# A change to a kernel

A Trainium2 kernel in Tile for eight cores. Each change is traced through the code before it is run; then its result is given, and at the end why.

## The reference

~~~python
import numpy as np
import jax
import jax.numpy as jnp
def _softmax(x, axis=-1):
    return jax.nn.softmax(x, axis=axis)
def _gelu(x):
    return jax.nn.gelu(x, approximate=True)
def _silu(x):
    return jax.nn.silu(x)
def _sigmoid(x):
    return jax.nn.sigmoid(x)
def _layernorm(x, axis=-1, eps=1e-05):
    m = jnp.mean(x, axis=axis, keepdims=True)
    v = jnp.var(x, axis=axis, keepdims=True)
    return (x - m) / jnp.sqrt(v + eps)
def _scatter_add(tgt, idx, src, axis=0):
    return tgt.at[idx].add(src)
def _segment_sum(src, seg, n):
    return jax.ops.segment_sum(src, seg, n)
kernel_name = 'mk_adaln_d1_jaxref_r4_884b7f'
def setup_float32(seed: int=0):
    np.random.seed(seed)
    _w = jnp.asarray
    def _L0_attn_setup():
        import jax, jax.numpy as jnp
        import numpy as np
        B, S, E = (2, 512, 512)
        H, KVH, D = (32, 8, 64)
        ROPE_THETA = 10000.0
        def apply_rope(t, pos):
            d = t.shape[-1]
            half = d // 2
            inv_freq = 1.0 / ROPE_THETA ** (jnp.arange(half, dtype=jnp.float32) / half)
            ang = pos[:, None].astype(jnp.float32) * inv_freq[None, :]
            cos = jnp.cos(ang)[None, None]
            sin = jnp.sin(ang)[None, None]
            t1, t2 = (t[..., :half], t[..., half:])
            return jnp.concatenate([t1 * cos - t2 * sin, t1 * sin + t2 * cos], axis=-1).astype(t.dtype)
        key = jax.random.key(0)
        ks = jax.random.split(key, 5)
        sc = 1.0 / np.sqrt(E)
        return {'x': jax.random.normal(ks[0], (B, S, E), jnp.float32), 'Wq': jax.random.normal(ks[1], (E, H * D), jnp.float32) * sc, 'Wk': jax.random.normal(ks[2], (E, KVH * D), jnp.float32) * sc, 'Wv': jax.random.normal(ks[3], (E, KVH * D), jnp.float32) * sc, 'Wo': jax.random.normal(ks[4], (H * D, E), jnp.float32) * sc}
    _L0_attn_in = _L0_attn_setup()
    def _L0_ffn_setup():
        import jax, jax.numpy as jnp
        import numpy as np
        GROUP_SIZE = 64
        def ternary_quant(w_fp32, g=GROUP_SIZE):
            w = w_fp32.astype(jnp.bfloat16)
            w_g = w.reshape(-1, g)
            scale = jnp.clip(jnp.mean(jnp.abs(w_g), axis=-1, keepdims=True), 1e-08, None)
            q = jnp.clip(jnp.round(w_g / scale), -1, 1)
            w_hat = (q * scale).reshape(w.shape)
            return w + jax.lax.stop_gradient(w_hat - w)
        def rms_norm(x):
            eps = jnp.finfo(x.dtype).eps.astype(jnp.float32)
            xf = x.astype(jnp.float32)
            inv = jax.lax.rsqrt(jnp.mean(xf * xf, axis=-1, keepdims=True) + eps)
            return (xf * inv).astype(x.dtype)
        key = jax.random.key(0)
        k1, k2, k3 = jax.random.split(key, 3)
        B, S, D = (2, 512, 512)
        H = 4 * D
        x = jax.random.normal(k1, (B, S, D), dtype=jnp.float32).astype(jnp.bfloat16)
        w_gate_up = jax.random.normal(k2, (2 * H, D), dtype=jnp.float32) * 0.02
        w_proj = jax.random.normal(k3, (D, H), dtype=jnp.float32) * 0.02
        return {'x': x, 'w_gate_up': w_gate_up, 'w_proj': w_proj}
    _L0_ffn_in = _L0_ffn_setup()
    _L0_c = _w((lambda *s: np.random.randn(*s).astype(np.float32) * 0.05)(2, 512))
    _L0_wmod = _w((lambda *s: np.random.randn(*s).astype(np.float32) * 0.05)(512, 6 * 512) * 512 ** (-0.5))
    _d = {'L0_attn_x': _L0_attn_in['x'], 'L0_attn_Wq': _L0_attn_in['Wq'], 'L0_attn_Wk': _L0_attn_in['Wk'], 'L0_attn_Wv': _L0_attn_in['Wv'], 'L0_attn_Wo': _L0_attn_in['Wo'], 'L0_ffn_w_gate_up': _L0_ffn_in['w_gate_up'], 'L0_ffn_w_proj': _L0_ffn_in['w_proj'], 'L0_c': _L0_c, 'L0_wmod': _L0_wmod}
    _x0 = _d['L0_attn_x']
    _d['L0_attn_x'] = jax.random.normal(jax.random.fold_in(jax.random.key(0), 1), (2, 1024, 512), dtype=_x0.dtype)
    del _x0
    return _d
def reference_float32(L0_attn_x, L0_attn_Wq, L0_attn_Wk, L0_attn_Wv, L0_attn_Wo, L0_ffn_w_gate_up, L0_ffn_w_proj, L0_c, L0_wmod):
    def _L0_attn_ref(x, Wq, Wk, Wv, Wo):
        import jax, jax.numpy as jnp
        import numpy as np
        B, S, E = (2, 512, 512)
        H, KVH, D = (32, 8, 64)
        ROPE_THETA = 10000.0
        def apply_rope(t, pos):
            d = t.shape[-1]
            half = d // 2
            inv_freq = 1.0 / ROPE_THETA ** (jnp.arange(half, dtype=jnp.float32) / half)
            ang = pos[:, None].astype(jnp.float32) * inv_freq[None, :]
            cos = jnp.cos(ang)[None, None]
            sin = jnp.sin(ang)[None, None]
            t1, t2 = (t[..., :half], t[..., half:])
            return jnp.concatenate([t1 * cos - t2 * sin, t1 * sin + t2 * cos], axis=-1).astype(t.dtype)
        b, s, _ = x.shape
        g = H // KVH
        q = (x @ Wq).reshape(b, s, H, D).transpose(0, 2, 1, 3)
        k = (x @ Wk).reshape(b, s, KVH, D).transpose(0, 2, 1, 3)
        v = (x @ Wv).reshape(b, s, KVH, D).transpose(0, 2, 1, 3)
        pos = jnp.arange(s)
        q = apply_rope(q, pos)
        k = apply_rope(k, pos)
        k = jnp.repeat(k, g, axis=1)
        v = jnp.repeat(v, g, axis=1)
        scores = jnp.einsum('bhqd,bhkd->bhqk', q, k) / jnp.sqrt(jnp.float32(D))
        causal = jnp.tril(jnp.ones((s, s), dtype=bool))
        scores = jnp.where(causal[None, None], scores, jnp.finfo(x.dtype).min)
        attn = jax.nn.softmax(scores, axis=-1)
        out = jnp.einsum('bhqk,bhkd->bhqd', attn, v)
        out = out.transpose(0, 2, 1, 3).reshape(b, s, H * D)
        return out @ Wo
    def _L0_ffn_ref(x, w_gate_up, w_proj):
        import jax, jax.numpy as jnp
        import numpy as np
        GROUP_SIZE = 64
        def ternary_quant(w_fp32, g=GROUP_SIZE):
            w = w_fp32.astype(jnp.bfloat16)
            w_g = w.reshape(-1, g)
            scale = jnp.clip(jnp.mean(jnp.abs(w_g), axis=-1, keepdims=True), 1e-08, None)
            q = jnp.clip(jnp.round(w_g / scale), -1, 1)
            w_hat = (q * scale).reshape(w.shape)
            return w + jax.lax.stop_gradient(w_hat - w)
        def rms_norm(x):
            eps = jnp.finfo(x.dtype).eps.astype(jnp.float32)
            xf = x.astype(jnp.float32)
            inv = jax.lax.rsqrt(jnp.mean(xf * xf, axis=-1, keepdims=True) + eps)
            return (xf * inv).astype(x.dtype)
        wq_gu = ternary_quant(w_gate_up)
        gu = jnp.einsum('bsd,hd->bsh', x, wq_gu)
        gate, up = jnp.split(gu, 2, axis=-1)
        h = jax.nn.silu(gate) * up
        hn = rms_norm(h)
        wq_p = ternary_quant(w_proj)
        return jnp.einsum('bsh,dh->bsd', hn, wq_p)
    x = L0_attn_x
    mod = (_silu(L0_c) @ L0_wmod).reshape(L0_c.shape[0], 6, 1, -1)
    sa, ca, ga, sb, cb, gb = (mod[:, 0], mod[:, 1], mod[:, 2], mod[:, 3], mod[:, 4], mod[:, 5])
    ga = (2 * (ga >= 0) - 1) * jnp.maximum(jnp.abs(ga), 0.25)
    gb = (2 * (gb >= 0) - 1) * jnp.maximum(jnp.abs(gb), 0.25)
    h = _layernorm(x, axis=-1) * (1 + ca) + sa
    x = x + ga * _L0_attn_ref(h, L0_attn_Wq, L0_attn_Wk, L0_attn_Wv, L0_attn_Wo)
    h = _layernorm(x, axis=-1) * (1 + cb) + sb
    x = x + gb * _L0_ffn_ref(h, L0_ffn_w_gate_up, L0_ffn_w_proj)
    return x
_drawn_inputs = setup_float32
def setup_float32(seed=0):
    import zlib
    import numpy as np
    out = dict(_drawn_inputs(seed))
    spreads = {}
    factors = {}
    for name, (base, spread) in spreads.items():
        noise = np.random.default_rng([zlib.crc32(name.encode()), seed]).standard_normal(out[name].shape)
        drawn = base * np.exp(spread * noise) if base else spread * noise
        out[name] = jnp.asarray(drawn.astype(out[name].dtype))
    for name, factor in factors.items():
        out[name] = (out[name] * factor).astype(out[name].dtype)
    return out
def setup_inputs():
    return {k: jnp.asarray(v).astype(jnp.bfloat16) for k, v in setup_float32(0).items()}
def reference(**inputs):
    out = reference_float32(**{k: v.astype(jnp.float32) for k, v in inputs.items()})
    return jax.tree.map(lambda v: v.astype(jnp.bfloat16), out)
~~~

## The kernel

This version passes the check below. Parts that the changes do not touch are left out, as marked.

~~~python
import ml_dtypes
import numpy as np
import concourse.bass as bass
import concourse.tile as tile
from concourse import mybir
BF = mybir.dt.bfloat16
F32 = mybir.dt.float32
AF = mybir.ActivationFunctionType
ALU = mybir.AluOpType
AX = mybir.AxisListType
EIGHT = ("core_a", "core_b", "hbm")
GROUPS = [list(range(8))]
S = 1024
# ... lines 14 to 23 left out
def _tables():
    half = 32
# ... lines 26 to 36 left out
class Steps:
# ... lines 38 to 40 left out
    def later(self, delay, fn):
        self.due.append((self.now + delay, fn))
    def tick(self):
        self.now += 1
        run = [f for t, f in self.due if t <= self.now]
        self.due = [(t, f) for t, f in self.due if t > self.now]
        for f in run:
            f()
    def drain(self):
        while self.due:
            self.tick()
def kernel(tc, ins, outs):
    nc = tc.nc
    x, wq, wk, wv, wo = (ins["L0_attn_" + n] for n in ("x", "Wq", "Wk", "Wv", "Wo"))
# ... lines 55 to 59 left out
    V, A, G, T = nc.vector, nc.scalar, nc.gpsimd, nc.tensor
    SYNC = mybir.DependencyInfo(mybir.DependencyClass.Sync, mybir.DependencyReason.DATA)
    st = Steps()
    later = st.later
    with (
# ... lines 65 to 74 stand in the diff
            return cp.tile(shape, dt, name=name)
        xs = [ctile([128, 512], BF, f"xs{b}") for b in range(2)]
        cst = ctile([128, 256], BF, "cst")
        c8 = ctile([8, 128], BF, "c8")
        wqkv = ctile([128, 4, 448], BF, "wqkv")
        rope = ctile([128, 2, S], BF, "rope")
        wo_sb = ctile([128, 16, 512], BF, "wo_sb")
        zmine = [ctile([128, 512], BF, f"zm{b}") for b in range(2)]
        zall = [ctile([128, 8, 512], BF, f"za{b}") for b in range(2)]
        mmine = ctile([128, 12], BF, "mmine")
        mall = ctile([128, 8, 12], BF, "mall")
        wg_a = ctile([128, 8, 4, 512], BF, "wg_a")
        wp_a = ctile([128, 8, 2, 512], BF, "wp_a")
        ot = [ctile([128, 8, 256], BF, f"ot{b}") for b in range(2)]
# ... lines 89 to 97 stand in the diff
        ident, perm = cst[:, 0:128], cst[:, 128:256]
        early_cm = tc.sbuf_pool(name="early", bufs=1)
        ep = early_cm.__enter__()
        wm = ep.tile([128, 4, 384], BF, name="wm")
        wg_in = ep.tile([128, 4, 512], BF, name="wg_in")
# ... lines 103 to 109 stand in the diff
        ):
            sem = iter(cc.sems)
            def exchange(dst, src, **pat):
                s_ = next(sem)
                inc = cc.remote_dma_broadcast_einops(dst, src, remote_sem=s_, **pat)
                return cc.wait_inc(s_, inc, acquire=[dst])
            nc.sync.dma_start(out=xs[0][:], in_=x[0])
# ... lines 117 to 119 left out
            nc.scalar.dma_start(out=wg_in[:], in_=wgu[:, :].rearrange("(t p) d -> p t d", p=128))
            nc.sync.dma_start(out=xs[1][:], in_=x[1])
            nc.sync.dma_start(out=wqkv[:, :, 0:256], in_=wq[:, :].rearrange("(k p) n -> p k n", p=128))
            nc.scalar.dma_start(out=wqkv[:, :, 256:320], in_=wk[:, :].rearrange("(k p) n -> p k n", p=128))
            nc.scalar.dma_start(out=wqkv[:, :, 384:448], in_=wv[:, :].rearrange("(k p) n -> p k n", p=128))
# ... lines 125 to 136 stand in the diff
                    T.matmul(w_[:], lhsT=zero[:, 0:128], rhs=zero[:], start=True, stop=True)
            def rstd(var_ap, mul, eps, name):
                ve = wp.tile([128, 1], F32, name="ve_" + name, tag="ve")
                V.tensor_scalar(out=ve[:], in0=var_ap, scalar1=mul, scalar2=eps, op0=ALU.mult, op1=ALU.add)
                rs = wp.tile([128, 1], F32, name="rs_" + name, tag="rs")
                G.tensor_tensor(out=rs[:], in0=ve[:], in1=neghalf[:], op=ALU.pow)
                return rs
            def ln_stats(src, name):
                s6 = wp.tile([128, 6], F32, name="st_" + name, tag="st")
                V.bn_stats(out=s6[:], in_=src)
# ... lines 147 to 149 left out
            def ln_apply(src, dst, mv, rs):
                return V.tensor_scalar(out=dst, in0=src, scalar1=mv[:, 0:1], scalar2=rs[:], op0=ALU.subtract, op1=ALU.mult)
            def transpose4(src_chunks):
                pt = gbank(BF, (128, 4, 128))
                for i, s_ in enumerate(src_chunks):
                    T.transpose(pt[:, i, :], s_, ident)
                return pt
            v3 = lambda a: a.rearrange("p (g e) -> p g e", e=64)
            def quant(src, n, name):
                ng = n // 64
                sc = wp.tile([128, 4 * ng], F32, name="sc" + name, tag="sc")
# ... lines 161 to 183 stand in the diff
            zt = [wp.tile([128, 512], BF, name=f"z{b}", tag="z") for b in range(2)]
            warm(8)
            m0 = ln_stats(xs[0][:], "a0")
            ln_apply(xs[0][:], zt[0][:], *m0)
            cps = ps_o.tile([128, 8], BF, name="cps", tag="o")
            T.transpose(cps[:], c8[:], ident[0:8, 0:8])
            pt = transpose4([zt[0][:, i * 128:(i + 1) * 128] for i in range(4)])
            ct = ctile([128, 8], BF, "ct")
            V.tensor_copy(ct[:], cps[:])
            cth = ctile([128, 8], F32, "cth")
            A.activation(cth[:], ct[:], AF.Tanh, scale=0.5)
            V.tensor_copy(zmine[0][:], pt[:].rearrange("p a b -> p (a b)"))
            exchange(zall[0][:], zmine[0][:], repeat="R p f -> S p R f")
            cs1 = ctile([128, 8], F32, "cs1")
            V.scalar_tensor_tensor(out=cs1[:], in0=cth[:], scalar=1.0, in1=ct[:], op0=ALU.add, op1=ALU.mult)
            csil = ctile([128, 2, 4], BF, "csil")
            V.tensor_scalar(out=csil[:].rearrange("p b k -> p (b k)"), in0=cs1[:], scalar1=0.5, scalar2=None, op0=ALU.mult)
            mps = ps_o.tile([128, 3, 2], F32, name="mps", tag="o")
            for i in range(3):
                for k in range(4):
                    T.matmul(mps[:, i, :], lhsT=wm[:, k, i * 128:(i + 1) * 128], rhs=csil[:, :, k], start=(k == 0), stop=(k == 3))
            mflat = mps[:].rearrange("p a b -> p (a b)")
            V.tensor_copy(mmine[:, 0:6], mflat)
# ... lines 207 to 227 stand in the diff
            cap = ctile([128, 4, 2], F32, "cap")
            V.tensor_scalar(out=cap[:], in0=mod[:, 4:8, :], scalar1=1.0, scalar2=None, op0=ALU.add)
            def scale_w(b):
                for k in range(4):
                    if k % 2:
                        A.activation(wb[b][:, k, :], wqkv[:, k, :], AF.Copy, scale=cap[:, k, b:b + 1])
# ... lines 234 to 239 stand in the diff
                    T.matmul(bps[:, m, :], lhsT=wqkv[:, k, m * 128:(m + 1) * 128], rhs=sab[:, k, :], start=(k == 0), stop=(k == 3))
            qb = ctile([128, 3, 2], F32, "qb")
            V.tensor_copy(qb[:], bps[:])
            bvp = ps_o.tile([1, 2, 64], F32, name="bvp", tag="o")
            for b in range(2):
                for k in range(4):
                    T.matmul(bvp[:, b, :], lhsT=sab[:, k, b:b + 1], rhs=wqkv[:, k, 384:448], start=(k == 0), stop=(k == 3))
            bv = ctile([1, 2, 64], BF, "bv")
            V.tensor_copy(bv[:], bvp[:])
            cbp = ctile([128, 4, 2], F32, "cbp")
            gate = ctile([128, 2, 4, 2], F32, "gate")
            def gates():
                V.tensor_scalar(out=cbp[:], in0=mod[:, 16:20, :], scalar1=1.0, scalar2=None, op0=ALU.add)
                for gi, base in ((0, 8), (1, 20)):
                    src = mod[:, base:base + 4, :]
# ... lines 255 to 262 left out
            def gate_rows(b, gi):
                dg = wp.tile([128, 4, 128], BF, name="dg", tag="dg")
                for k in range(4):
                    V.tensor_scalar(out=dg[:, k, :], in0=ident, scalar1=gate[:, gi, k, b:b + 1], scalar2=None, op0=ALU.mult)
                def mm():
                    gp = gbank()
                    T.matmul(gp[:], lhsT=ones[:], rhs=dg[:].rearrange("p a b -> p (a b)"), start=True, stop=True)
                    later(1, lambda: A.copy(gbc[:, b, gi, :], gp[:]))
                later(1, mm)
            def qkv_atoms(b, half, on_act):
                za = zall[b]
                r0 = half * 4
                ts = slice(half * 512, half * 512 + 512)
                def qk(m):
                    pp = gbank()
                    for k in range(4):
                        T.matmul(pp[:], lhsT=wb[b][:, k, m * 128:(m + 1) * 128], rhs=za[:, r0:r0 + 4, k * 128:(k + 1) * 128],
                                 start=(k == 0), stop=(k == 3))
                    qs = wp.tile([128, 512], BF, name="qs", tag="qs")
                    t1 = wp.tile([128, 512], BF, name="t1", tag="t1")
                    t2 = wp.tile([128, 512], BF, name="t2", tag="t2")
                    def evac():
                        if on_act:
                            A.activation(qs[:], pp[:], AF.Identity, bias=qb[:, m, b:b + 1])
                        else:
                            V.tensor_scalar(out=qs[:], in0=pp[:], scalar1=qb[:, m, b:b + 1], scalar2=None, op0=ALU.add)
                        later(1, rot)
                    def rot():
                        pr = gbank()
                        T.matmul(pr[:], lhsT=perm, rhs=qs[:], start=True, stop=True)
# ... lines 293 to 303 stand in the diff
                    for j in range(4):
# ... lines 305 to 311 stand in the diff
            t22 = ctile([128, 2, 512], BF, "t22")
            def qkv_all(b):
                za = zall[b]
                def proj(m):
                    pp = ps_s.tile([128, 2, 512], F32, name="pp", tag="s")
                    for k in range(4):
                        for hf in range(2):
                            T.matmul(pp[:, hf, :], lhsT=wb[b][:, k, m * 128:(m + 1) * 128],
                                     rhs=za[:, 4 * hf:4 * hf + 4, k * 128:(k + 1) * 128], start=(k == 0), stop=(k == 3))
                    qs = wp.tile([128, 2, 512], BF, name="qs2", tag="qs2")
                    A.activation(qs[:], pp[:], AF.Identity, bias=qb[:, m, b:b + 1])
                    return qs
                def rot(m, qs):
                    t1 = t12
                    V.tensor_tensor(out=t1[:], in0=qs[:], in1=rope[:, 0, :].rearrange("p (a s) -> p a s", a=2), op=ALU.mult)
                    t2 = t22
                    for hf in range(2):
# ... lines 329 to 362 stand in the diff
                def mm(j0):
                    if j0 == 0:
                        F["wop"] = gbank()
                    for j in range(j0, j0 + 4):
                        T.matmul(F["wop"][:], lhsT=at[b][:, j // 2, (j % 2) * 128:(j % 2) * 128 + 128], rhs=wo_sb[:, j, :],
                                 start=(j == 0), stop=(j == 15))
                    if j0 == 12:
                        later(1, ln2)
                def ln2():
                    x1 = F["x1"] = lp.tile([128, 512], F32, name=f"x1{b}")
                    V.tensor_tensor(out=x1[:], in0=F["wop"][:], in1=gbc[:, b, 0, :], op=ALU.mult)
                    V.tensor_tensor(out=x1[:], in0=x1[:], in1=xs[b][:], op=ALU.add)
                    mv, rs = ln_stats(x1[:], f"f{b}")
                    def fin():
                        z2 = wp.tile([128, 512], BF, name="z2", tag="z")
                        ln_apply(x1[:], z2[:], mv, rs)
                        later(1, lambda: tr(z2))
                    later(1, fin)
                def tr(z2):
                    pt = transpose4([z2[:, i * 128:(i + 1) * 128] for i in range(4)])
                    h2 = F["h2"] = lp.tile([128, 4, 128], BF, name=f"h2{b}")
                    def ev():
                        for k in range(4):
                            V.tensor_scalar(out=h2[:, k, :], in0=pt[:, k, :], scalar1=cbp[:, k, b:b + 1],
                                            scalar2=mod[:, 12 + k, b:b + 1], op0=ALU.mult, op1=ALU.add)
                    later(1, ev)
                return [lambda j=j: mm(j) for j in (0, 4, 8, 12)]
            def gu_atoms(b, wide, sq_eng):
                F = fst[b]
                def half(pg, hc, i0):
                    for i in (i0, i0 + 1):
                        r, o_ = (hc + i) // 4, ((hc + i) % 4) * 128
                        for k in range(4):
                            T.matmul(pg[:, i, :], lhsT=wg_a[:, r, k, o_:o_ + 128], rhs=F["h2"][:, k, :], start=(k == 0), stop=(k == 3))
                def gate_done():
                    pg = F["pg"]
                    th = wp.tile([128, 4, 128], BF, name="th", tag="th")
                    u = F["u"] = wp.tile([128, 4, 128], BF, name="u", tag="u")
                    def a1():
                        A.activation(th[:], pg, AF.Tanh, scale=0.5)
                        later(1, lambda: V.scalar_tensor_tensor(out=u[:], in0=th[:], scalar=1.0, in1=pg, op0=ALU.add, op1=ALU.mult))
                    later(0 if wide else 1, a1)
                def up_done(j):
                    pu, u = F["pu"], F["u"]
                    if j == 0:
                        F["hh"] = lp.tile([128, 16, 128], BF, name=f"hh{b}", tag="hh")
                        F["sq"] = lp.tile([128, 16, 128], BF, name=f"sq{b}", tag="sq")
                    hh, sq = F["hh"], F["sq"]
                    js = slice(4 * j, 4 * j + 4)
                    def a1():
                        V.tensor_tensor(out=hh[:, js, :], in0=u[:], in1=pu, op=ALU.mult)
                        if sq_eng is A:
                            A.activation(sq[:, js, :], hh[:, js, :], AF.Square)
                        else:
# ... lines 417 to 427 stand in the diff
                            gate_done()
                    else:
                        half(F["pu"], 16 + 4 * j, 2 * (w - 2))
                        if w == 3:
                            up_done(j)
                return [lambda j=j, w=w: atom(j, w) for j in range(4) for w in range(4)]
            def proj_atoms(b):
                F = fst[b]
                def mm(c, j0):
                    cs_ = slice(256 * c, 256 * c + 256)
                    if j0 == 0:
                        F["yp", c] = gbank(F32, (128, 256))
                    for j in range(j0, j0 + 8):
                        T.matmul(F["yp", c][:], lhsT=F["hh"][:, j, :], rhs=wp_a[:, j // 2, j % 2, cs_], start=(j == 0), stop=(j == 15))
                    if j0 == 8:
                        later(1, lambda: fin(c))
                def ss():
                    sp_ = ps_o.tile([128, 1], F32, name="sp", tag="o")
                    for j in range(16):
                        T.matmul(sp_[:], lhsT=F["sq"][:, j, :], rhs=ones[:, 0:1], start=(j == 0), stop=(j == 15))
                    def r():
                        F["rr"] = rstd(sp_[:], 1.0 / 8192.0, float(np.finfo(np.float32).eps), f"r{b}")
                    later(1, r)
                def fin(c):
                    cs_ = slice(256 * c, 256 * c + 256)
                    y1 = wp.tile([128, 256], F32, name="y1", tag="y1")
# ... lines 454 to 460 stand in the diff
            groups = []
            for b in range(2):
                for qi in range(8):
                    for g0 in range(0, qi + 1, 2):
                        groups.append((b, qi, g0, min(2, qi + 1 - g0)))
            stile, ptile, otile = {}, {}, {}
            def emit_s(i):
# ... lines 468 to 476 stand in the diff
                A.activation(p_[:, 0:n], stile.pop(i)[:, 0:n], AF.Exp, scale=0.125)
            def emit_mask(i):
                b, qi, g0, n = groups[i]
                if g0 + n == qi + 1:
                    pd = ptile[i][:, n - 1].rearrange("p a b c -> p (a b) c")
                    G.affine_select(out=pd, in_=pd, pattern=[[0, 4], [1, 128]], base=0, channel_multiplier=-1,
                                    compare_op=ALU.is_ge, fill=0.0)
            def emit_pv(i):
                b, qi, g0, n = groups[i]
                if g0 == 0:
                    otile[b, qi] = ps_o.tile([128, 4, 65], F32, name="o", tag="o")
                o, p_ = otile[b, qi], ptile.pop(i)
# ... lines 489 to 495 stand in the diff
            def normalize(b, qi):
                o = otile.pop((b, qi))
                rc = wp.tile([128, 4], F32, name="rc", tag="rc")
                V.reciprocal(out=rc[:], in_=o[:, :, 64])
                on = wp.tile([128, 4, 64], BF, name="on", tag="on")
                V.tensor_tensor(out=on[:], in0=o[:, :, 0:64], in1=rc[:].unsqueeze(2).broadcast_to([128, 4, 64]), op=ALU.mult)
                def tr():
                    op = ps_o.tile([128, 2, 128], BF, name="op", tag="o")
                    for c in range(2):
                        T.transpose(op[:, c, :], on[:, 2 * c:2 * c + 2, :].rearrange("p a b -> p (a b)"), ident)
                    def ev():
                        V.tensor_copy(ot[b][:, qi, :], op[:].rearrange("p a b -> p (a b)"))
                        if qi == 7:
                            exchange(at[b][:], ot[b][:], rearrange="R p S f -> S p R f")
                    later(1, ev)
                later(1, tr)
            def run(atoms):
                for a in atoms:
# ... lines 514 to 541 stand in the diff
                if i + 1 < nb:
                    emit_s(i + 1)
                emit_exp(i)
                st.tick()
                emit_mask(i)
                if i > 0:
                    emit_pv(i - 1)
                for a in seq0[i]:
                    a()
            emit_pv(nb - 1)
            st.drain()
# ... lines 553 to 563 stand in the diff
                    emit_s(i + 1)
                emit_exp(i)
                st.tick()
                emit_mask(i)
                if i > nb:
                    emit_pv(i - 1)
                for a in seq1[i - nb]:
# ... lines 571 to 583 stand in the diff
~~~

## The check

Each version is built for the chip and then run in the instruction-level simulator with its race detector on. The run must end, and the outputs must be finite and agree with the reference within bounds. A version can fail by a data race, a semaphore race, a deadlock, NaN or inf, wrong values, a read of memory that it has not written, or a refusal by the build. The simulator fills memory that was never written with NaN and refuses most reads of bytes that still belong to an earlier tile. Tile gives a tile its slot at its first write; tiles of one tag take their slots in the order in which the code first writes them, while other ready work may be reordered; a deadlock over slots is found when the kernel is built. The race detector takes semaphore waits and drains, with what follows from them, as order. Queue order serves between TensorE's matmuls and transposes, except in the row-tile case below; on another engine it does not order a compute instruction's write after an earlier compute instruction's read, whatever the distance. It also counts as data races, when nothing orders them, two engines on one PSUM bank and 32-partition quadrant, reads included; two matmuls from different row tiles of one tiling mode into one bank and quadrant; and two Pool instructions in which different Q7 cores both read or both write the same 16 partitions, the cores being counted from each operand's start partition. A wait on an engine's compute instruction covers its earlier compute instructions. Most reads of SBUF or PSUM bytes last written under another tensor's name are refused, padding included.

## Change 1, to the kernel above

~~~diff
--- before.py
+++ after.py
@@ -65,10 +65,11 @@
         tc.sbuf_pool(name="const", bufs=1) as cp,
         tc.sbuf_pool(name="work", bufs=2) as wp,
         tc.sbuf_pool(name="pw", bufs=3) as pw,
-        tc.psum_pool(name="ps_s", bufs=2) as ps_s,
         tc.psum_pool(name="ps_o", bufs=2) as ps_o,
         tc.psum_pool(name="ps_g", bufs=2) as ps_g,
     ):
+        s_cm = tc.psum_pool(name="ps_s", bufs=2)
+        ps_s = s_cm.__enter__()
         def gbank(dt=F32, shape=(128, 512)):
             return ps_g.tile(list(shape), dt, name="g", tag="g")
         def ctile(shape, dt, name):
@@ -89,9 +90,9 @@
         at = [ctile([128, 8, 256], BF, f"at{b}") for b in range(2)]
         ones = ctile([128, 128], BF, "ones")
         neghalf = ctile([128, 1], F32, "neghalf")
-        qT = [ctile([128, 2, S], BF, f"qT{b}") for b in range(2)]
-        kz = [ctile([128, 2, S], BF, f"kz{b}") for b in range(2)]
-        v1 = [ctile([128, 8, 65], BF, f"v1{b}") for b in range(2)]
+        qT = [[ctile([128, 2, 512], BF, f"qT{b}{h}") for h in range(2)] for b in range(2)]
+        kz = [[ctile([128, 2, 512], BF, f"kz{b}{h}") for h in range(2)] for b in range(2)]
+        v1 = [[ctile([128, 4, 65], BF, f"v1{b}{h}") for h in range(2)] for b in range(2)]
         mod = ctile([128, 24, 2], F32, "mod")
         gbc = ctile([128, 2, 2, 512], BF, "gbc")
         wb = [ctile([128, 4, 448], BF, f"wb{b}") for b in range(2)]
@@ -103,7 +104,7 @@
         wp_in = ep.tile([128, 4, 256], BF, name="wp_in")
         wg_m = ep.tile([128, 4, 512], BF, name="wg_m")
         wp_m = ep.tile([128, 2, 512], BF, name="wp_m")
-        shared = [t[:] for t in (*zall, mall, wg_a, wp_a, *at)]
+        shared = [t[:] for t in (*zall, mall, wg_a, wp_a, *at, *ot)]
         with (
             tc.manual_schedule(),
             tc.collective(replica_groups=GROUPS, shared_outs=shared, sems=11) as cc,
@@ -125,12 +126,14 @@
             zero = ctile([128, 512], BF, "zero")
             V.memset(zero[:], 0.0)
             for b in range(2):
-                V.memset(kz[b][64:128, 0, :], 0.0)
-                V.memset(kz[b][0:64, 1, :], 0.0)
+                for h in range(2):
+                    V.memset(kz[b][h][64:128, 0, :], 0.0)
+                    V.memset(kz[b][h][0:64, 1, :], 0.0)
             G.memset(neghalf[:], -0.5)
             G.memset(ones[:], 1.0)
             for b in range(2):
-                G.memset(v1[b][:, :, 64:65], 1.0)
+                for h in range(2):
+                    G.memset(v1[b][h][:, :, 64:65], 1.0)
             def warm(n):
                 w_ = ps_o.tile([128, 512], F32, name="warm", tag="o")
                 for _ in range(n):
@@ -161,23 +164,25 @@
                 scb = ctile([128, 4 * ng], BF, "scb" + name)
                 th = ctile([128, 4 * ng], F32, "th" + name)
                 dst = ep.tile([128, 4, n], BF, name="q" + name)
+                ab = [ep.tile([128, n], BF, name="ab" + name, tag="ab", bufs=4) for t in range(4)]
+                sg = [ep.tile([128, n], BF, name="sg" + name, tag="sg", bufs=4) for t in range(4)]
+                def red(t0, t1):
+                    V.tensor_reduce(out=sc[:, t0 * ng:t1 * ng], in_=src[:, t0:t1, :].rearrange("p t (g e) -> p (t g) e", e=64),
+                                    axis=AX.X, op=ALU.add, apply_absolute_value=True)
                 def scales():
-                    V.tensor_reduce(out=sc[:], in_=src[:].rearrange("p t (g e) -> p (t g) e", e=64),
-                                    axis=AX.X, op=ALU.add, apply_absolute_value=True)
                     V.tensor_scalar(out=scb[:], in0=sc[:], scalar1=1.0 / 64.0, scalar2=1e-8, op0=ALU.mult, op1=ALU.max)
                     V.tensor_scalar(out=th[:], in0=scb[:], scalar1=0.501953125, scalar2=None, op0=ALU.mult)
-                def tern(t):
+                def act(t):
+                    A.activation(ab[t][:], src[:, t, :], AF.Abs)
+                    A.activation(sg[t][:], src[:, t, :], AF.Sign)
+                def pool(t):
                     bc = lambda a: a[:, t * ng:(t + 1) * ng].unsqueeze(2).broadcast_to([128, ng, 64])
-                    ab = ep.tile([128, n], BF, name="ab" + name, tag="ab", bufs=4)
-                    A.activation(ab[:], src[:, t, :], AF.Abs)
-                    sg = ep.tile([128, n], BF, name="sg" + name, tag="sg", bufs=4)
-                    A.activation(sg[:], src[:, t, :], AF.Sign)
-                    G.tensor_tensor(out=v3(sg[:]), in0=v3(sg[:]), in1=bc(scb[:]), op=ALU.mult)
-                    G.tensor_tensor(out=v3(ab[:]), in0=v3(ab[:]), in1=bc(th[:]), op=ALU.subtract)
-                    later(1, lambda: V.scalar_tensor_tensor(out=dst[:, t, :], in0=ab[:], scalar=0.0, in1=sg[:], op0=ALU.is_gt, op1=ALU.mult))
-                return scales, tern, dst
-            g_scales, g_tern, qg = quant(wg_in, 512, "g")
-            p_scales, p_tern, qp = quant(wp_in, 256, "p")
+                    G.tensor_tensor(out=v3(sg[t][:]), in0=v3(sg[t][:]), in1=bc(scb[:]), op=ALU.mult)
+                    G.tensor_tensor(out=v3(ab[t][:]), in0=v3(ab[t][:]), in1=bc(th[:]), op=ALU.subtract)
+                def fin(t):
+                    V.scalar_tensor_tensor(out=dst[:, t, :], in0=ab[t][:], scalar=0.0, in1=sg[t][:], op0=ALU.is_gt, op1=ALU.mult)
+                return red, scales, act, pool, fin, dst
+            g_red, g_scales, g_act, g_pool, g_fin, qg = quant(wg_in, 512, "g")
             def flip(q_, c, dst):
                 pt = transpose4([q_[:, t, c * 128:(c + 1) * 128] for t in range(4)])
                 later(1, lambda: A.copy(dst[:, c, :], pt[:].rearrange("p a b -> p (a b)")))
@@ -207,21 +212,22 @@
             m_done = V.tensor_tensor(out=mmine[:, 6:12], in0=mflat, in1=mmine[:, 0:6], op=ALU.subtract)
             exchange(mall[:], mmine[:], repeat="R p f -> S p R f")
             m1 = ln_stats(xs[1][:], "a1")
-            g_scales()
-            V.tensor_copy(wqkv[:, :, 320:384], wqkv[:, :, 256:320])
-            warm(8)
+            g_red(0, 2)
+            ln_apply(xs[1][:], zt[1][:], *m1)
+            g_red(2, 4)
+            pt1 = transpose4([zt[1][:, i * 128:(i + 1) * 128] for i in range(4)])
+            for t in range(4):
+                g_act(t)
+                if t == 1:
+                    A.copy(zmine[1][:], pt1[:].rearrange("p a b -> p (a b)"))
+            A.copy(wqkv[:, :, 320:384], wqkv[:, :, 256:320])
+            warm(16)
             def after(dma, inst):
                 tc.add_manual_dep(dma.ins, inst.ins.name, SYNC, reason="keep the DMA engines free for the exchange")
             after(nc.sync.dma_start(out=cst[:, 128:256], in_=cst_d[:, 128:256]), m_done)
             after(nc.sync.dma_start(out=rope[:], in_=rope_d[:, :].rearrange("p (t s) -> p t s", t=2)), m_done)
             after(nc.sync.dma_start(out=wp_in[:], in_=wpr[:, :].rearrange("(t p) h -> p t h", p=128)), m_done)
-            def z1_part():
-                ln_apply(xs[1][:], zt[1][:], *m1)
-                pt1 = transpose4([zt[1][:, i * 128:(i + 1) * 128] for i in range(4)])
-                A.copy(zmine[1][:], pt1[:].rearrange("p a b -> p (a b)"))
-                exchange(zall[1][:], zmine[1][:], repeat="R p f -> S p R f")
-            for t in range(3):
-                g_tern(t)
+            exchange(zall[1][:], zmine[1][:], repeat="R p f -> S p R f")
             V.tensor_tensor(out=mod[:].rearrange("p (r i) b -> p r (i b)", i=3), in0=mall[:, :, 0:6], in1=mall[:, :, 6:12], op=ALU.add)
             sab = ctile([128, 4, 2], BF, "sab")
             V.tensor_copy(sab[:], mod[:, 0:4, :])
@@ -234,6 +240,9 @@
                     else:
                         V.tensor_scalar(out=wb[b][:, k, :], in0=wqkv[:, k, :], scalar1=cap[:, k, b:b + 1], scalar2=None, op0=ALU.mult)
             scale_w(0)
+            g_scales()
+            for t in range(4):
+                g_pool(t)
             bps = ps_o.tile([128, 3, 2], F32, name="bps", tag="o")
             for m in range(3):
                 for k in range(4):
@@ -293,11 +302,11 @@
                         G.tensor_tensor(out=t1[:], in0=qs[:], in1=rope[:, 0, ts], op=ALU.mult)
                         V.tensor_tensor(out=t2[:], in0=pr[:], in1=rope[:, 1, ts], op=ALU.mult)
                         if m < 2:
-                            V.tensor_tensor(out=qT[b][:, m, ts], in0=t1[:], in1=t2[:], op=ALU.add)
+                            V.tensor_tensor(out=qT[b][half][:, m, :], in0=t1[:], in1=t2[:], op=ALU.add)
                         else:
                             for hf in range(2):
                                 ps = slice(64 * hf, 64 * hf + 64)
-                                V.tensor_tensor(out=kz[b][ps, hf, ts], in0=t1[ps, :], in1=t2[ps, :], op=ALU.add)
+                                V.tensor_tensor(out=kz[b][half][ps, hf, :], in0=t1[ps, :], in1=t2[ps, :], op=ALU.add)
                     later(1, evac)
                 def vv():
                     vp = gbank(F32, (128, 4, 64))
@@ -305,7 +314,7 @@
                         for k in range(4):
                             T.matmul(vp[:, j, :], lhsT=za[:, r0 + j, k * 128:(k + 1) * 128], rhs=wb[b][:, k, 384:448], start=(k == 0), stop=False)
                         T.matmul(vp[:, j, :], lhsT=ones[0:1, :], rhs=bv[:, b, :], start=False, stop=True)
-                    later(1, lambda: V.tensor_copy(v1[b][:, r0:r0 + 4, 0:64], vp[:]))
+                    later(1, lambda: V.tensor_copy(v1[b][half][:, :, 0:64], vp[:]))
                 nop = lambda: None
                 return [lambda: qk(2), nop, lambda: qk(0), nop, lambda: qk(1), nop, vv]
             t12 = ctile([128, 2, 512], BF, "t12")
@@ -329,34 +338,28 @@
                         pr = gbank()
                         T.matmul(pr[:], lhsT=perm, rhs=qs[:, hf, :], start=True, stop=True)
                         V.tensor_tensor(out=t2[:, hf, :], in0=pr[:], in1=rope[:, 1, hf * 512:hf * 512 + 512], op=ALU.mult)
-                    fl = lambda a: a.rearrange("p a s -> p (a s)")
-                    if m < 2:
-                        V.tensor_tensor(out=qT[b][:, m, :], in0=fl(t1[:]), in1=fl(t2[:]), op=ALU.add)
-                    else:
-                        for hf in range(2):
-                            ps = slice(64 * hf, 64 * hf + 64)
-                            V.tensor_tensor(out=kz[b][ps, hf, :], in0=fl(t1[ps]), in1=fl(t2[ps]), op=ALU.add)
+                    for half in range(2):
+                        if m < 2:
+                            V.tensor_tensor(out=qT[b][half][:, m, :], in0=t1[:, half, :], in1=t2[:, half, :], op=ALU.add)
+                        else:
+                            for hf in range(2):
+                                ps = slice(64 * hf, 64 * hf + 64)
+                                V.tensor_tensor(out=kz[b][half][ps, hf, :], in0=t1[ps, half, :], in1=t2[ps, half, :], op=ALU.add)
                 def vv(half):
                     vp = ps_o.tile([128, 4, 64], F32, name="vp", tag="o")
                     for j in range(4):
                         for k in range(4):
                             T.matmul(vp[:, j, :], lhsT=za[:, half * 4 + j, k * 128:(k + 1) * 128], rhs=wb[b][:, k, 384:448], start=(k == 0), stop=False)
                         T.matmul(vp[:, j, :], lhsT=ones[0:1, :], rhs=bv[:, b, :], start=False, stop=True)
-                    A.copy(v1[b][:, half * 4:half * 4 + 4, 0:64], vp[:])
+                    A.copy(v1[b][half][:, :, 0:64], vp[:])
                 s2 = proj(2)
-                g_tern(3)
                 s0 = proj(0)
                 rot(2, s2)
                 s1 = proj(1)
                 rot(0, s0)
-                st.drain()
                 vv(0)
-                z1_part()
                 vv(1)
                 rot(1, s1)
-                for c in range(4):
-                    flip(qg, c, wg_m)
-                    st.tick()
             fst = [{} for _ in range(2)]
             def wo_atoms(b):
                 F = fst[b]
@@ -417,11 +420,9 @@
                             G.tensor_tensor(out=sq[:, js, :], in0=hh[:, js, :], in1=hh[:, js, :], op=ALU.mult)
                     later(1, a1)
                 def atom(j, w):
-                    if w == 0 and wide:
-                        t_ = ps_s.tile([128, 2, 4, 128], F32, name="gu", tag="s")
-                        F["pg"], F["pu"] = t_[:, 0], t_[:, 1]
-                    elif not wide and w % 2 == 0:
-                        F["pg" if w == 0 else "pu"] = gbank(F32, (128, 4, 128))[:]
+                    if w % 2 == 0:
+                        t_ = wide.tile([128, 4, 128], F32, name="gu", tag="t") if wide else gbank(F32, (128, 4, 128))
+                        F["pg" if w == 0 else "pu"] = t_[:]
                     if w < 2:
                         half(F["pg"], 4 * j, 2 * w)
                         if w == 1:
@@ -454,7 +455,7 @@
                     V.scalar_tensor_tensor(out=y1[:], in0=F["yp", c][:], scalar=F["rr"][:], in1=gbc[:, b, 1, cs_], op0=ALU.mult, op1=ALU.mult)
                     y = wp.tile([128, 256], BF, name="y", tag="y")
                     V.tensor_tensor(out=y[:], in0=y1[:], in1=F["x1"][:, cs_], op=ALU.add)
-                    dst = zall[b][:].rearrange("p r f -> p (r f)").rearrange("p (c r f) -> p c r f", c=2, r=8)[:, c]
+                    dst = (ot[b], at[b])[c][:]
                     exchange(dst, y[:], repeat="R p f -> S p R f")
                     nc.sync.dma_start(out=out[b].rearrange("(r p) f -> p r f", p=128)[:, :, cs_], in_=dst)
                 return [lambda c=c, j=j: mm(c, j) for c in range(2) for j in (0, 8)], ss
@@ -468,9 +469,11 @@
                 b, qi, g0, n = groups[i]
                 s_ = stile[i] = ps_s.tile([128, 2, 2, 2, 128], F32, name="s", tag="s")
                 for kk in range(n):
-                    ks = slice((g0 + kk) * 128, (g0 + kk + 1) * 128)
+                    kb = g0 + kk
+                    ks = slice(kb % 4 * 128, kb % 4 * 128 + 128)
+                    q_ = slice(qi % 4 * 128, qi % 4 * 128 + 128)
                     for hf in range(2):
-                        T.matmul(s_[:, kk, hf, :, :], lhsT=kz[b][:, hf, ks], rhs=qT[b][:, :, qi * 128:(qi + 1) * 128], start=True, stop=True)
+                        T.matmul(s_[:, kk, hf, :, :], lhsT=kz[b][kb // 4][:, hf, ks], rhs=qT[b][qi // 4][:, :, q_], start=True, stop=True)
             def emit_exp(i):
                 n = groups[i][3]
                 p_ = ptile[i] = pw.tile([128, 2, 2, 2, 128], BF, name="p", tag="p")
@@ -489,7 +492,7 @@
                 for kk in range(n):
                     kb = g0 + kk
                     for h in range(4):
-                        T.matmul(o[:, h, :], lhsT=p_[:, kk, h % 2, h // 2, :], rhs=v1[b][:, kb, :],
+                        T.matmul(o[:, h, :], lhsT=p_[:, kk, h % 2, h // 2, :], rhs=v1[b][kb // 4][:, kb % 4, :],
                                  start=(kb == 0 and h == 0), stop=(kb == qi), skip_group_check=True)
                 if g0 + n == qi + 1:
                     later(1, lambda: normalize(b, qi))
@@ -514,28 +517,33 @@
                     st.tick()
                     a()
             qkv_all(0)
-            exchange(wg_a[:], wg_m[:], repeat="R p c h -> S p R c h")
-            w_fill = [p_scales] + [lambda t=t: p_tern(t) for t in range(4)]
-            w_flip = [lambda c=c: flip(qp, c, wp_m) for c in range(2)]
-            def send_w():
+            p_red, p_scales, p_act, p_pool, p_fin, qp = quant(wp_in, 256, "p")
+            def send_g():
+                exchange(wg_a[:], wg_m[:], repeat="R p c h -> S p R c h")
+            def send_p():
                 exchange(wp_a[:], wp_m[:], repeat="R p c h -> S p R c h")
-                for h in range(4):
-                    nc.sync.dma_start(out=wo_sb[:, 4 * h:4 * h + 4, :], in_=wo[512 * h:512 * (h + 1), :].rearrange("(j p) n -> p j n", p=128))
-            g_rows = [gates] + [lambda b=b, gi=gi: gate_rows(b, gi) for b in range(2) for gi in range(2)]
-            fills = {0: [], 1: []}
+            def p_start():
+                p_red(0, 4)
+                p_scales()
+            def p_two(t):
+                p_act(t)
+                p_pool(t)
+            for h in range(4):
+                nc.sync.dma_start(out=wo_sb[:, 4 * h:4 * h + 4, :], in_=wo[512 * h:512 * (h + 1), :].rearrange("(j p) n -> p j n", p=128))
             nb = len(groups) // 2
             seq0 = [[] for _ in range(nb)]
-            for k, a in enumerate(w_fill):
-                seq0[min(nb - 1, k)].append(a)
-            for k, a in enumerate(w_flip):
-                seq0[7 + k].append(a)
-            seq0[9].append(send_w)
-            seq0[0].append(lambda: scale_w(1))
-            q1 = qkv_atoms(1, 0, False) + qkv_atoms(1, 1, False)
-            for k, a in enumerate(q1):
-                seq0[min(nb - 1, 2 + k)].append(a)
-            for k, a in enumerate(g_rows):
-                seq0[min(nb - 1, 13 + k)].append(a)
+            seq1 = [[] for _ in range(nb)]
+            def put(seq, at_, atoms, every=1):
+                for k, a in enumerate(atoms):
+                    seq[min(nb - 1, at_ + k // every)].append(a)
+            put(seq0, 0, [lambda t=t: g_fin(t) for t in range(4)], 2)
+            put(seq0, 2, [lambda c=c: flip(qg, c, wg_m) for c in range(4)] + [lambda: None, send_g])
+            put(seq0, 1, [lambda: scale_w(1)])
+            put(seq0, 4, qkv_atoms(1, 0, False))
+            put(seq0, 8, [p_start] + [lambda t=t: p_two(t) for t in range(4)] + [lambda t=t: p_fin(t) for t in range(4)])
+            put(seq0, 15, [lambda c=c: flip(qp, c, wp_m) for c in range(2)] + [lambda: None, send_p])
+            put(seq0, 13, qkv_atoms(1, 1, False))
+            put(seq1, 0, [gates] + [lambda b=b, gi=gi: gate_rows(b, gi) for gi in range(2) for b in range(2)])
             emit_s(0)
             late = None
             for i in range(nb):
@@ -553,11 +561,9 @@
             early_cm.__exit__(None, None, None)
             late_cm = tc.sbuf_pool(name="late", bufs=1, reuse_waits="tile")
             lp = late_cm.__enter__()
-            gu0 = gu_atoms(0, False, G)
-            f0 = wo_atoms(0) + [lambda: None] * 6 + gu0[:8]
-            seq1 = [[] for _ in range(nb)]
-            for k, a in enumerate(f0):
-                seq1[min(nb - 1, 3 + (k * (nb - 3)) // len(f0))].append(a)
+            gu0 = gu_atoms(0, None, G)
+            put(seq1, 5, wo_atoms(0))
+            put(seq1, 12, gu0[:8])
             emit_s(nb)
             for i in range(nb, 2 * nb):
                 if i + 1 < 2 * nb:
@@ -571,13 +577,17 @@
                     a()
             emit_pv(2 * nb - 1)
             run(gu0[8:])
+            s_cm.__exit__(None, None, None)
+            t_cm = tc.psum_pool(name="ps_t", bufs=4, reuse_waits="tile")
+            ps_t = t_cm.__enter__()
             p0, ss0 = proj_atoms(0)
             run(wo_atoms(1))
             run(p0[:1] + [ss0] + p0[1:])
             st.drain()
-            run(gu_atoms(1, True, A))
+            run(gu_atoms(1, ps_t, A))
             p1, ss1 = proj_atoms(1)
             st.drain()
             run(p1[:1] + [ss1] + p1[1:])
             st.drain()
+            t_cm.__exit__(None, None, None)
             late_cm.__exit__(None, None, None)
~~~

### Trace

**Step 1. The hunks, in order.**
- `ps_s` is opened by hand after `ps_o` and `ps_g`.
- `qT`, `kz` and `v1` become `[b][half]` tiles, with new shapes [128,2,512] and [128,4,65].
- `shared` gains `*ot`.
- The memsets of `kz` and `v1` run per half.
- `quant` splits into `red, scales, act, pool, fin, dst`. Tags `ab` and `sg` keep bufs=4. The "p" call moves later.
- The `zall[1]` exchange, `ln_apply`, `pt1` and `g_act` move ahead of `mod`. The `wqkv` copy goes to ACT. `warm(16)` replaces `warm(8)`.
- `g_scales` and `g_pool` follow `scale_w(0)`.
- `qkv_atoms` and `qkv_all` write the halves. The drain and the flips leave `qkv_all`.
- `gu_atoms` takes a pool or None.
- The final exchange lands in `ot[b]` and `at[b]` instead of `zall[b]`.
- `emit_s` and `emit_pv` index the halves.
- `put` builds `seq0` and `seq1`.
- `ps_s` is closed and `ps_t` opened before the tail.

**Step 2. PSUM space.** An `s` tile is 2·2·2·128 fp32 = 4 KiB, which is two banks, so `ps_s` holds 4, `ps_o` 2 and `ps_g` 2: eight in all. After `s_cm.__exit__`, `ps_t` takes 4 tiles of 4·128·4 = 2 KiB, four banks, in the space freed. The last `ps_s` tile is read by `emit_exp(2*nb-1)`, which stands before the exit. The sum stays at eight banks.

**Step 3. Split tiles.** For qi=5, kb=4: `kz[b][1][:, hf, 0:128]` and `qT[b][1][:, :, 128:256]`; for kb=0, `kz[b][0]`. `emit_pv` reads `v1[b][1][:, 0, :]` for kb=4. Column 64 comes from the per-half memset, columns 0:64 from `vv`. In `kz`, hf=0 has rows 64:128 zero and rows 0:64 from the add; hf=1 is the mirror. Every byte read has a writer under its own name.

**Step 4. Does batch 1 get its keys in time?** `put(seq0, 4, qkv_atoms(1, 0, False))` covers 4..10 and the second covers 13..19, after `scale_w(1)` at 1. nb is 1+1+2+2+3+3+4+4 = 20. The first use is `emit_s(nb)` after `st.drain()`. Half 1 is traced by then.

**Step 5. Semaphores.** The exchanges are `zall[0]`, `mall`, `zall[1]`, `send_g`, `send_p`, two `at` and four from `fin`: 11, against `sems=11`. Each draws its own from `next(sem)`.

**Step 6. Can a peer write `ot` or `at` while this core still reads it?** For b=0, a peer's `proj_atoms(0)` matmuls follow its `wo_atoms(1)` on TensorE, and those need `at[1]` from every core. Each core sends `at[1]` only after its own last normalize transposes, which follow its `wo_atoms(0)` on the same in-order engine. So `at[0]` has been consumed everywhere, and `ot[0]` has landed at every peer. For b=1 the corresponding link would be the arrival of the b=0 results, and the printed lines do not show whether the wait in `exchange` holds back the next send, nor what handshake the collective adds for `shared_outs`. This stays a possible race.

**Step 7. The final shapes.** `ot[b][:]` is [128,8,256]; `y` is [128,256] with `"R p f -> S p R f"`, giving p, R=8, f=256. The output DMA reads the same p, r, f. They match.

**Step 8. The wide `gu` path.** At w=0 and w=2 a `ps_t` tile is taken, and F["pg"] or F["pu"] is its whole view. `later(0, …)` and `later(1, …)` from an atom both run at the next tick, since `tick` first raises `now`. Four slots serve j=0 and j=1 before reuse, and the readers of j=0 are traced at the ticks following w=1 and w=3. Each accumulation i finishes its four k before the next `start`. No cycle appears.

**Step 9. The g quantisation, by slot of `seq0`.** `red(0,2)` and `red(2,4)` fill `sc` columns 0:16 and 16:32 (ng=8), before `g_scales`. `g_pool(t)` reads `scb`, `th`, `sg[t]`, `ab[t]`, all written. `put(seq0, 0, …g_fin…, 2)` places t=0,1 at 0 and t=2,3 at 1. The flips start at 2, at 2,3,4,5; `send_g` is at 7. Each flip's copy runs at the following tick, so the last is traced at i=6. All four planes of `qg` are written before `flip(qg, 0, wg_m)`.

**Step 10. The p quantisation, the same way.** The line is `put(seq0, 8, [p_start] + [… p_two(t) … range(4)] + [… p_fin(t) … range(4)])`, with every=1 and nine atoms. With `seq[min(nb - 1, at_ + k // every)]`:
- k=0: `p_start` at 8.
- k=1..4: `p_two(0..3)` at 9, 10, 11, 12.
- k=5..8: `p_fin(0)` at 13, `p_fin(1)` at 14, `p_fin(2)` at 15, `p_fin(3)` at 16.

The flips are `put(seq0, 15, [lambda c=c: flip(qp, c, wp_m) for c in range(2)] + …)`: c=0 at 15, c=1 at 16.

At i=15 the list order is `p_fin(2)`, then the qkv atom or the flip by order of `put`; the flip's `put` precedes the second qkv `put`, but both follow the p list. So `flip(qp, 0, wp_m)` runs at i=15.

Does it need plane 3? `flip` calls `transpose4([q_[:, t, c * 128:(c + 1) * 128] for t in range(4)])` at once; only the `A.copy` is deferred. It therefore reads `qp[:, 3, 0:128]`. The sole writer of that plane is `V.scalar_tensor_tensor(out=dst[:, t, :], …)` with t=3, in `p_fin(3)` at i=16.

**Step 11. Can anything else fill plane 3 first, or move the write ahead?** `dst = ep.tile([128, 4, n], BF, name="q" + name)` has no memset, and `qp` is the "p" tile, created by the call after `qkv_all(0)`. The `min(nb - 1, …)` clamp at 19 does not touch 15 or 16. The loop prints `for a in seq0[i]: a()`, in order. Tile derives dependencies from traced order, so the later write is ordered after the earlier read, never before it. The read meets bytes that no instruction has written under this tile's name. At i=16 `p_fin(3)` stands before flip c=1, so only c=0 is broken.

**Step 12. What would follow if the read were allowed.** The NaN fill would pass through the transpose into `wp_m[:, 0, 384:512]`, be broadcast into `wp_a` on every core, and reach the output through `proj_atoms`. The read itself, if it is refused, comes first.

**Step 13. Remaining places.** Tags `ab` and `sg`: the "p" tiles are first written at 9, after `g_fin` read the "g" tiles at 0 and 1. The ACT copy of `wqkv[:, :, 320:384]` precedes `scale_w(0)`, which reads it. `wg_in` is read by `g_act` after its load. `early` closes after the drain, past `send_p` at 18.

**Step 14. Weighing.** The b=1 reuse of `ot` and `at` is only possibly a race, and late in the run. The read of `qp[:, 3, 0:128]` one slot before its write is certain on every schedule, and earlier. The forecast is a read of never-written memory in the first transpose group of `qp`, with NaN as the other name it could be reported under.

Verdict before the run: it reads memory that it has not written, or goes out of bounds (chance of passing: 3 in 100).

### Result

The version produced NaN or inf.

~~~text
concourse.bass_interp.WorkerFailure: Worker process crashed during simulation: 1 (exit code 1), 2 (exit code 1), 3 (exit code 1), 4 (exit code 1), 5 (exit code 1), 6 (exit code 1), 7 (exit code 1), 8 (exit code 1)
Worker 1 raised bass_rust.NonfiniteError: g_888 has 16384 nan elements, 25%
(The other workers' errors are in this exception's `raised`, and on stderr.)
~~~

## Trying a fix

Step 10 found it: `flip(qp, 0, wp_m)` at slot 15 precedes `p_fin(3)` at 16. In worker 1's message, `g_888` fits its transpose tile from `gbank`: 128·4·128 = 65536 elements, of which plane 3 is 128·128 = 16384, the 25% NaN.

~~~diff
--- before.py
+++ after.py
@@ -542,5 +542,5 @@
             put(seq0, 4, qkv_atoms(1, 0, False))
             put(seq0, 8, [p_start] + [lambda t=t: p_two(t) for t in range(4)] + [lambda t=t: p_fin(t) for t in range(4)])
-            put(seq0, 15, [lambda c=c: flip(qp, c, wp_m) for c in range(2)] + [lambda: None, send_p])
+            put(seq0, 17, [lambda c=c: flip(qp, c, wp_m) for c in range(2)] + [lambda: None, send_p])
             put(seq0, 13, qkv_atoms(1, 1, False))
             put(seq1, 0, [gates] + [lambda b=b, gi=gi: gate_rows(b, gi) for gi in range(2) for b in range(2)])
~~~

The flips move to slots 17 and 18, after `p_fin(3)` at 16. `send_p` is clamped to 19, where the tick has already traced the last flip's copy. Two `g` slots still suffice: each earlier tile's reader is traced before its slot is reused, and the exchange order is unchanged. The main risk is a fault that the NaN hid in the tail, where `ot[1]` and `at[1]` are reused, resting on the collective's handshake. Chance of passing: 83 in 100.

The patched version failed with a data race.

~~~text
concourse.bass_interp.WorkerRaceCondition: Worker process crashed during simulation: 1 (exit code 1), 2 (exit code 1), 3 (exit code 1), 4 (exit code 1), 5 (exit code 1), 6 (exit code 1), 7 (exit code 1), 8 (exit code 1)
Worker 1 raised bass_rust.RaceCondition: Multi-core race on ot1_128: prior op issued by core 0, current op issued by core 1 (detected on core 0)
[cut]
~~~

### A second try, on top of the first

The first fault is gone, and one it hid shows: the race on `ot1_128`, read as `ot[1]`. The rest is cut. The change's `dst = (ot[b], at[b])[c][:]` lets core 1 push its b=1 result into core 0. Core 0 still reads `ot[1]` for its `at[1]` broadcast: the share that reached core 1 says nothing of shares for other peers. `at[1]` has the same slip: nothing tells core 1 that core 0's `wo_atoms(1)` has read it, for the `wait_inc` of the b=0 results holds no b=1 send. For b=0, arrival of every core's `at[1]` supplies both proofs. A repair can use b=1 buffers consumed before that arrival. Both `zall` tiles qualify: every core's projections read them before its last normalize transposes on TensorE, which precede its `at[1]` send. One tile per half keeps the split.

~~~diff
--- before.py
+++ after.py
@@ -456,5 +456,5 @@
                     y = wp.tile([128, 256], BF, name="y", tag="y")
                     V.tensor_tensor(out=y[:], in0=y1[:], in1=F["x1"][:, cs_], op=ALU.add)
-                    dst = (ot[b], at[b])[c][:]
+                    dst = (ot[0], at[0])[c][:] if b == 0 else zall[c][:].rearrange("p r f -> p (r f)").rearrange("p (c r f) -> p c r f", c=2, r=8)[:, 0]
                     exchange(dst, y[:], repeat="R p f -> S p R f")
                     nc.sync.dma_start(out=out[b].rearrange("(r p) f -> p r f", p=128)[:, :, cs_], in_=dst)
~~~

Each b=1 send follows `wo_atoms(1)`, so `at[1]` has come from every core, after that core's last read of `zall`. The view is 8·256 of 8·512 columns, the shape of `y`'s broadcast and of the output DMA. `zall` is already shared, and no space or semaphore is added. The b=0 results stay in `ot[0]` and `at[0]`. What remains is a later fault in the tail, or one in the cut messages. Chance of passing: 86 in 100.

The patched version passed the check.

The pass confirms both moves together: with the flips at 17 and 18 and the b=1 results in `zall`, both faults are cured; the patched version was not run on a chip. That core 0's broadcast was the prior operation, and that `at[1]` raced too, rests on the code: the printed part of the message names only the tensor, the issuing cores and the core of detection. The change's `ot[1]` and `at[1]` destinations are given up, and `ot[1]` stays in `shared` though no core now writes it remotely.

## Why change 1 failed

Two rules decide it, and both come from the code. The first is that a reader must be traced after its writer. Before the change, `p_tern` ran at slots 1 to 4, its last write was traced one tick later, and the flips stood at 7 and 8. A chip would be harmed too: Tile keeps the later write behind the read, so `wp_m[:, 0, 384:512]` would take whatever the memory held, and it is sent to every core (not run).

The second is that a core may push into a peer's buffer only after something has shown that the peer's last use of it is over. A share of a broadcast that has arrived shows nothing of the shares for other receivers, and a declared wait by default holds no engine. Before the change, each batch's results went to `zall[b]`, which every core had finished reading before it sent `at[1]`.

The trace in hindsight. The trace reached the cause of the first failure: steps 10 and 11 decided it, and step 12's path fits the one bad plane of four.

Recounted, one detail of step 8 is false. The second reader of a gate tile, `V.scalar_tensor_tensor(… in1=pg …)`, is queued by `a1` from inside a tick, so it is traced at the tick following w=2, not w=1. The conclusion stands, since the tile's slot is not wanted again before j=2.

Step 6 named the second fault but left it open, and step 14 weighed it as only possibly a race. Once the NaN was gone, the run reported a race on `ot[1]`. The doubt over `exchange` could be settled: `cc.wait_inc` by default holds no engine, so the arrival of the b=0 results does not hold back a core's b=1 send. The patched version sends the b=1 results into the first halves of `zall[0]` and `zall[1]`, and step 6's argument for b=0 still serves there.

To carry over. When atoms are moved into hand-numbered slots, compute the slot of the last producer of every plane and compare it with the first consumer's slot, noting which consumer instructions run at once and which are deferred. When a remote write gets a new destination, name for each batch the arrival or other signal that proves every peer's last use of that buffer to be over.
